# A change to a kernel

A Trainium2 kernel in raw Bass. Each change is traced through the code before it is run; then its result is given, and at the end why.

## The inputs

From the reference program:

~~~python
kernel_name = 'mk_xattn_ffn_d1_seqx_r4_5dd2bf'
~~~

The reference program's inputs, by name, type and shape:

~~~text
x: float32 [4, 1024, 256]
ctx_1024: float32 [4, 154, 256]
L0_xattn_Wq: float32 [256, 256]
L0_xattn_bq: float32 [256]
L0_xattn_Wk: float32 [256, 256]
L0_xattn_bk: float32 [256]
L0_xattn_Wv: float32 [256, 256]
L0_xattn_bv: float32 [256]
L0_xattn_Wo: float32 [256, 256]
L0_xattn_bo: float32 [256]
L0_ffn_router_w: float32 [256, 8]
L0_ffn_router_b: float32 [8]
L0_ffn_expert_up: float32 [8, 1024, 256]
L0_ffn_expert_down: float32 [8, 256, 1024]
~~~

## The kernel

This version passes the check below. Parts that the changes do not touch are left out, as marked.

~~~python
from contextlib import ExitStack
import concourse.bass as bass
from concourse import mybir
P = 128
B, S, D = 4, 1024, 256
SK = 154
H, HD = 16, 16
E, F = 8, 1024
DC = D // P
TOKENS = B * S
TILES = TOKENS // P
PAIRS = TILES // 2
BATCH_TILES = S // P
# ... lines 14 to 16 left out
COLS = H * SK
CHUNKS = -(-COLS // P)
PADDED = CHUNKS * P
GROUPS = [(c, o, n) for c in range(DC) for o, n in ((0, 3), (3, 3), (6, 2))]
SLOTS = 3
TURNS = CHUNKS // 4
VH = HD + 1
VCOLS = 3 * 2 * VH
KREST = SK - P
DOWN_AT = DC * F
EW = DOWN_AT + F // P * D
# ... lines 28 to 39 stand in the diff
F16 = mybir.dt.float16
BF16 = mybir.dt.bfloat16
I32 = mybir.dt.int32
ALU = mybir.AluOpType
ACT = mybir.ActivationFunctionType
# ... lines 45 to 51 stand in the diff
    for p in range(PAIRS + 2):
        late, mid, more = 0 <= p - 2 < PAIRS, 0 <= p - 1 < PAIRS, p + 1 < PAIRS
        for what, there in (("n2", late), ("at0", mid), ("x", more), ("at1", mid)):
# ... lines 55 to 71 left out
        return PJ_USE[p, what]
    return p * 5 + b + (PJ_USE[FIRST_BODY, what] - 5 * FIRST_BODY if what != "count" else PJ_USE[FIRST_BODY + 3, what] - 5 * (FIRST_BODY + 3))
def tile_there(t):
# ... lines 75 to 81 stand in the diff
        def sem(name):
            return ctx.enter_context(nc.semaphore(name))
        n2_dram = nc.dram_tensor("n2_dram", [TOKENS, D], F32, kind="Internal").ap()
# ... lines 85 to 87 left out
        W = sb("W", [P, E * EW])
        Vall = W[:, EARLY * EW:EARLY * EW + B * CHUNKS * VCOLS // 2].bitcast(BF16)
        KB = W[:, (EARLY + 1) * EW:(EARLY + 1) * EW + B * COLS]
        rest = W[:, (EARLY + 1) * EW + B * COLS:E * EW]
        wk_sb = rest[:, 0:512].rearrange("p (c n) -> p c n", c=DC)
        wv_sb = rest[:, 512:1024].rearrange("p (c n) -> p c n", c=DC)
        qT = rest[:, 1024:1536].rearrange("p (c t k) -> p c t k", c=DC, t=2)
        q_odd = rest[:, 1536:1792].rearrange("p (c k) -> p c k", c=DC)
        cst = sb("cst", [P, C_ALL])
        ident = cst[:, C_ID:C_ID + P]
        tri = sb("tri", [P, P], BF16)
        ones = sb("ones", [P, P], BF16)
        sel = sb("sel", [P, 4, SELW], BF16)
        wq_sb = sb("wq_sb", [P, DC, D])
        wo_sb = sb("wo_sb", [P, DC, D])
        wr_sb = sb("wr_sb", [P, DC, E])
        bq_sb = sb("bq_sb", [P, DC])
        bk_sb = sb("bk_sb", [P, DC])
# ... lines 106 to 114 stand in the diff
        xt = sb("xt", [P, 2, D])
        xn = sb("xn", [P, 2, D])
        xnT = sb("xnT", [P, 2, DC, P])
# ... lines 118 to 121 left out
        mx = sb("mx", [P, H])
        SX = sb("SX", [P, 2, PADDED])
        hi = sb("hi", [P, PADDED], F16)
# ... lines 125 to 132 stand in the diff
        atT = sb("atT", [P, DC, P])
        xr = sb("xr", [P, 2, D])
        x2 = sb("x2", [P, 2, D])
# ... lines 136 to 138 left out
        n2 = sb("n2", [P, 2, D])
# ... lines 140 to 142 left out
        T8 = BATCH_TILES
        rt = sb("rt", [P, 8, T8, E])
        rs = sb("rs", [P, 8, T8])
        Mb = sb("Mb", [P, T8, E], BF16)
        cnt = sb("cnt", [P, E])
# ... lines 148 to 158 stand in the diff
        xgT = lo[:, 4 * D:8 * D].bitcast(F32).rearrange("p (s c k) -> p s c k", s=2, c=DC)
        hh = SX[:, :, 0:F]
        hT = SX[:, :, F:2 * F]
        y = lo[:, 0:4 * D].bitcast(F32).rearrange("p (s d) -> p s d", s=2)
        banks = ctx.enter_context(nc.psum_tensor("banks", [P, 8, 512], F32))
        SC = [banks[:, s, :] for s in range(SLOTS)]
        PT = [banks[:, 3 + s, :] for s in range(2)]
        O = banks[:, 5, :]
        TR = banks[:, 6, :]
        PJ = banks[:, 7, :]
        UP = [[banks[:, 2 * s + u, :] for u in range(2)] for s in range(2)]
        HTp = [banks[:, 4 + s, :] for s in range(2)]
        XTp = banks[:, 6, :]
        Y = banks[:, 7, :]
        cst_in_s = sem("constants_loaded")
        ctx_in = sem("context_and_wk_loaded")
        wv_in = sem("wv_loaded")
        wts_in = sem("attention_weights_loaded")
# ... lines 177 to 186 stand in the diff
        list_set = sem("list_filler_made")
        x_loaded = sem("x_loaded")
        ln1_step = sem("ln1_step")
# ... lines 190 to 209 left out
        idg_ready = sem("rows_to_gather")
        ids_ready = sem("rows_to_add")
        gathered = [sem(f"gathered{s}") for s in range(GROUP)]
# ... lines 213 to 216 left out
        added = sem("rows_added")
        META_STEPS = 11
        block = ctx.enter_context(nc.Block())
# ... lines 220 to 225 stand in the diff
            nc.sync.sem_inc(n2_stored, 32)
            sp.dma_start(ctx_sb, ctxT.rearrange("(c p) b k -> p c b k", p=P)).then_inc(ctx_in, 16)
# ... lines 228 to 236 stand in the diff
                if not isinstance(p, int) or p > 0:
# ... lines 238 to 243 stand in the diff
            sp.dma_start(bq_sb[:], bq).then_inc(wts_in, 16)
            sp.dma_start(br_sb[:], br).then_inc(wts_in, 16)
            sp.dma_start(bo_bc[:], bo.unsqueeze(0).broadcast_to([P, D])).then_inc(wts_in, 16)
            def load_xr(m, par):
                if not tile_there(m):
                    return
                if not isinstance(m, int) or m > 1:
                    sp.wait_ge(ln2_step, 2 * m - 3)
                sp.dma_start(xr[:, par, :], x_tiles[bass.ds(m, 1)].rearrange("o p d -> p (o d)")).then_inc(xr_loaded[par], 16)
            def store(m, par):
                if not tile_there(m):
                    return
                sp.wait_ge(n2_done, m + 1)
                sp.wait_ge(x2_stored, 16 * m + 32)
                sp.wait_ge(n2_stored, 16 * m + 32)
                sp.dma_start(out_rows[bass.ds(m * P, P)], x2[:, par, :]).then_inc(x2_stored, 16)
                sp.dma_start(n2_dram[bass.ds(m * P, P)], n2[:, par, :]).then_inc(n2_stored, 16)
# ... lines 261 to 271 left out
            sp.wait_ge(s_full, 6 * 2 * BATCH_TILES)
# ... lines 273 to 277 left out
            sp.wait_ge(meta_step, META_STEPS)
            sp.wait_ge(scattered, 16 * 2 * TILES + 16)
            def load_rows(g):
                if not isinstance(g, int) or g > 0:
                    sp.wait_ge(idg_ready, GROUP * (g - 1) + 1)
                for j in range(GROUP):
                    t = g * GROUP + j
# ... lines 285 to 295 stand in the diff
            nc.gpsimd.memset(eps[:], EPS).then_inc(init_done, 1)
            nc.gpsimd.memset(gate[:], 0.0).then_inc(init_done, 1)
            nc.gpsimd.sem_inc(gate_step, 1)
            nc.gpsimd.memset(filler[:, :, 0], NOBODY).then_inc(list_set, 1)
            nc.gpsimd.memset(filler[:, :, 1], 0.0).then_inc(list_set, 1)
# ... lines 301 to 312 stand in the diff
            def rstd1(p):
                pool.wait_ge(ln1_step, LN1_STEPS * p + 2)
                nc.gpsimd.tensor_tensor(rs1[:], mv1[:, :, 1], eps[:], ALU.add).then_inc(ln1_rstd, 1)
                pool.wait_ge(ln1_rstd, 2 * p + 1)
                nc.gpsimd.tensor_tensor(rs1[:], rs1[:], half_pow[:], ALU.pow).then_inc(ln1_rstd, 1)
            def residual(m, par, nth):
                pool.wait_ge(xr_loaded[par], 16 * (nth + 1))
                nc.gpsimd.tensor_tensor(xr[:, par, :], xr[:, par, :], bo_bc[:], ALU.add).then_inc(xr_ready, 1)
            def rstd2(m):
                pool.wait_ge(ln2_step, 2 * m + 2)
                nc.gpsimd.tensor_tensor(rs2[:, 0:1], mv2[:, 1:2], eps[:, 0:1], ALU.add).then_inc(ln2_rstd, 1)
                pool.wait_ge(ln2_rstd, 2 * m + 1)
                nc.gpsimd.tensor_tensor(rs2[:, 1:2], rs2[:, 0:1], half_pow[:, 0:1], ALU.pow).then_inc(ln2_rstd, 1)
            def scatter(b, part):
                pool.wait_ge(rt_step, ROUTE_STEPS * (b + 1) + 1)
                gate_op(b * 4 + part)
                for t in range(part * T8 // 4, (part + 1) * T8 // 4):
                    for k in range(2):
                        pool.indirect_dma_start(
# ... lines 332 to 337 stand in the diff
                    if par == 0 and pair_there(p + 1):
                        rstd1(p + 1)
                    if tile_there(m):
# ... lines 341 to 363 left out
            def gather(t, j, count):
                pool.wait_ge(idg_ready, t + 1)
                if not isinstance(t, int) or t >= GROUP:
                    pool.wait_ge(xt_full, t - GROUP + 1)
                gate_op(count)
                pool.indirect_dma_start(
                    out=xg[:, j, :], out_offset=None, in_=n2_dram,
                    in_offset=bass.IndirectOffsetOnAxis(ap=idg[:, j, :], axis=0)).then_inc(gathered[j], 16)
            def add_rows(t, j, count):
                pool.wait_ge(y_done, t + 1)
                pool.wait_ge(ids_ready, t + 1)
                if not isinstance(t, int) or t > 0:
                    pool.wait_ge(added, 16 * t)
                gate_op(count)
                pool.indirect_dma_start(
                    out=out_rows, out_offset=bass.IndirectOffsetOnAxis(ap=ids[:, j % 2, :], axis=0),
                    in_=y[:, j % 2, :], in_offset=None, bounds_check=TOKENS - 1, oob_is_err=False,
                    compute_op=ALU.add).then_inc(added, 16)
            for t in range(AHEAD):
                gather(t, t, 4 * B + t)
            def group(g):
                for j in range(GROUP):
                    t = g * GROUP + j
# ... lines 387 to 398 stand in the diff
            pe.wait_ge(ctx_in, 48)
            for f in range(DC):
                for h in range(2):
                    for c in range(DC):
                        last = mm(banks[:, 2 * f + h, 0:2 * SK], wk_sb[:, c, f * P:(f + 1) * P],
                                  ctx_sb[:, c, 2 * h:2 * h + 2, :], start=c == 0, stop=c == DC - 1)
# ... lines 405 to 433 stand in the diff
                for t in range(2):
                    for c in range(DC):
                        last = nc.tensor.transpose(TR[:, (2 * t + c) * P:(2 * t + c + 1) * P],
                                                   xn[:, t, c * P:(c + 1) * P], ident)
                last.then_inc(tr_full, 1)
            def project_q(tr, use):
                pe.wait_ge(tr_empty, tr + 1)
                pe.wait_ge(pj_empty, use)
                for f in range(DC):
                    for c in range(DC):
                        last = mm(PJ[:, f * 2 * P:(f + 1) * 2 * P], wq_sb[:, c, f * P:(f + 1) * P],
                                  xnT[:, :, c, :], start=c == 0, stop=c == DC - 1, skip_group_check=True)
                last.then_inc(pj_full, 1)
# ... lines 447 to 455 left out
            def turn_probs(k, par, j):
                if not tile_there(k):
                    return
                heads = min(-(-(j + 1) * 4 * P // SK), H)
# ... lines 460 to 463 left out
                for c in range(4):
                    last = nc.tensor.transpose(PT[(par + j) % 2][:, c * P:(c + 1) * P],
                                               SX[:, par, (4 * j + c) * P:(4 * j + c + 1) * P], ident)
                last.then_inc(pt_full, 1)
            def weigh(k, par, pair, j):
# ... lines 469 to 474 left out
                for c in range(4 * j, 4 * j + 4):
                    h0 = P * c // SK
                    w = VH if h0 == H - 1 else 2 * VH
                    for n, (probs, part) in enumerate(((hi, 0), (hi, 1), (hi, 2), (lo, 0), (lo, 1))):
                        at = c * VCOLS + part * 2 * VH
                        last = mm(O[:, h0 * VH:h0 * VH + w], probs[:, c * P:(c + 1) * P],
# ... lines 481 to 483 left out
            def turn_attn(m, use):
                pe.wait_ge(attn_done, m + 1)
                pe.wait_ge(tr_empty, use)
                for c in range(DC):
                    last = nc.tensor.transpose(TR[:, c * P:(c + 1) * P], attn[:, c * P:(c + 1) * P], ident)
# ... lines 489 to 495 left out
            def turn_n2(p, use):
                pe.wait_ge(n2_done, 2 * p + 2)
                pe.wait_ge(tr_empty, use)
                for par in range(2):
                    for c in range(DC):
                        last = nc.tensor.transpose(TR[:, (2 * par + c) * P:(2 * par + c + 1) * P], n2[:, par, c * P:(c + 1) * P], ident)
                last.then_inc(tr_full, 1)
            def logits(tr, use):
                pe.wait_ge(tr_empty, tr + 1)
                pe.wait_ge(pj_empty, use)
                for c in range(DC):
                    last = mm(PJ[0:E, 0:2 * P], wr_sb[:, c, :], n2T[:, c, :], start=c == 0, stop=c == DC - 1)
                last.then_inc(pj_full, 1)
            def turn_logits():
                for t in range(2):
                    last = nc.tensor.transpose(PJ[:, t * E:(t + 1) * E], lgT[:, t * P:(t + 1) * P], ident[0:E, 0:E])
                last.then_inc(pj_full, 1)
            def count_experts(b, use):
# ... lines 514 to 516 left out
                for t in range(T8):
                    last = mm(PJ[:, (t + 1) * E:(T8 + 1) * E].rearrange("p (t e) -> p t e", e=E), ones[:],
# ... lines 519 to 521 left out
            def tick(p, par, b, routes=False):
# ... lines 523 to 525 left out
                late, mid, more = pair_there(p - 2), tile_there(m), pair_there(p + 1)
# ... lines 527 to 552 left out
            def body(p, b, routes=False):
                if pair_there(p):
                    pe.wait_ge(pj_empty, pj_use(p, b, "first") if isinstance(p, int) else pj_use(p, b, "first") - 1)
                tick(p, 0, b)
                if pair_there(p):
                    pe.wait_ge(q_ready, p + 1)
# ... lines 559 to 570 stand in the diff
            with pe.Fori(0, B - 1) as b:
                with pe.Fori(0, BATCH_PAIRS - 1) as j:
                    body(b * BATCH_PAIRS + j + FIRST_BODY, b)
                body(b * BATCH_PAIRS + (FIRST_BODY + BATCH_PAIRS - 1), b, routes=True)
            for p in range(LAST_BODY + 1, PAIRS + 2):
                body(p, B - 1, routes=p == PAIRS + 1)
            pe.wait_ge(pj_empty, pj_use(PAIRS + 1, B - 1, "count") + 1)
            pe.wait_ge(meta_step, META_STEPS)
            pe.wait_ge(experts_in, 32 * E)
            def turn_tokens(t, j, g):
# ... lines 581 to 583 left out
                for c in range(DC):
                    last = nc.tensor.transpose(XTp[:, c * P:(c + 1) * P], xg[:, j, c * P:(c + 1) * P], ident)
                last.then_inc(xt_full, 1)
            def up(t, par):
# ... lines 588 to 591 left out
                for u in range(2):
                    for c in range(DC):
                        last = mm(UP[par][u], xgT[:, par, c, :], W[:, bass.ds(v + (c * F + u * 512), 512)],
                                  start=c == 0, stop=c == DC - 1)
                    last.then_inc(up_full, 1)
                return v
            def turn_hidden(t, par):
                for u in range(2):
# ... lines 600 to 602 left out
                    for c in range(4):
                        k = 4 * u + c
                        last = nc.tensor.transpose(HTp[u][:, c * P:(c + 1) * P], hh[:, par, k * P:(k + 1) * P], ident)
                    last.then_inc(ht_full, 1)
            def down(t, par):
                v = pe.value_load(exw[0:1, bass.ds(t, 1)], min_val=0, max_val=(E - 1) * EW)
                for k in range(F // P):
# ... lines 610 to 615 left out
                    last = mm(Y[:, 0:D], hT[:, par, k * P:(k + 1) * P], W[:, bass.ds(v + (DOWN_AT + k * D), D)],
                              start=k == 0, stop=k == F // P - 1)
                last.then_inc(y_full, 1)
            def step(t, j, g, turn=True, more=True):
                turn_hidden(t, j % 2)
                if more:
                    up(t + 1, (j + 1) % 2)
                if turn:
                    turn_tokens(t + 2, (j + 2) % GROUP, g + (j + 2) // GROUP)
                down(t, j % 2)
            turn_tokens(0, 0, 0)
            up(0, 0)
# ... lines 628 to 655 stand in the diff
                    act.wait_ge(pj_full, before)
                A(xnT[:], TR[:].rearrange("p (t c k) -> p t c k", t=2, c=DC), ACT.Copy).then_inc(tr_empty, 1)
            def take_q(p, pj):
                act.wait_ge(pj_full, pj + 1)
                for f in range(DC):
                    A(qT[:, f, 0, :], PJ[:, f * 2 * P:f * 2 * P + P], ACT.Identity, bias=bq_sb[:, f:f + 1])
                    last = A(q_odd[:, f, :], PJ[:, f * 2 * P + P:(f + 1) * 2 * P], ACT.Identity, bias=bq_sb[:, f:f + 1])
                last.then_inc(pj_empty, 1)
            def take_q_odd(p, made):
# ... lines 665 to 667 left out
                A(qT[:, :, 1, :], q_odd, ACT.Copy).then_inc(q_ready, 1)
            def expo(n, par, g):
# ... lines 670 to 673 left out
                for h in range(w):
                    head = c * (H // DC) + o + h
                    last = A(SX[:, par, head * SK:(head + 1) * SK], SC[g % SLOTS][:, h * SK:(h + 1) * SK], ACT.Exp,
                             bias=mx[:, head:head + 1], scale=-1.0)
                last.then_inc(exp_done, 1)
            def take_hi(k, par, j):
# ... lines 680 to 684 left out
                A(hi[:, j * 4 * P:(j + 1) * 4 * P], PT[(par + j) % 2], ACT.Copy).then_inc(hi_done, 1)
            def take_atT(tr, before):
                act.wait_ge(tr_full, tr + 1)
                act.wait_ge(pj_full, before)
                A(atT[:], TR[:, 0:D].rearrange("p (c k) -> p c k", c=DC), ACT.Copy).then_inc(tr_empty, 1)
# ... lines 690 to 693 left out
            def take_lgT(pj):
                act.wait_ge(pj_full, pj + 1)
                A(lgT[:], PJ[0:E, 0:2 * P], ACT.Identity, bias=br_sb[:, 0:1]).then_inc(pj_empty, 1)
            def take_lg(pj, b, j):
                act.wait_ge(pj_full, pj + 1)
                act.wait_ge(rt_step, ROUTE_STEPS * b + 1)
                A(Lg[:, bass.ds(j * 2 * E, 2 * E)], PJ[:, 0:2 * E], ACT.Copy).then_inc(pj_empty, 1)
            def router_exp(b):
                act.wait_ge(rt_step, ROUTE_STEPS * b + 3)
                A(rt[:, 1], rt[:, 0], ACT.Exp).then_inc(rt_exp, 1)
            def tick(p, par, b, j, routes=False):
                n = p * 2 + par
                k, m = n - 1, n - 2
                late, mid, more = pair_there(p - 2), tile_there(m), pair_there(p + 1)
# ... lines 708 to 710 left out
                for g in range(6):
# ... lines 712 to 725 left out
                        take_lg(pj_use(p, b, "lgt"), b, j)
                    if g == 5 and par == 0 and more:
                        take_xnT(tr_use(p, "x"), before)
# ... lines 729 to 736 stand in the diff
                with act.Fori(0, BATCH_PAIRS - 1) as j:
                    body(b * BATCH_PAIRS + j + FIRST_BODY, b, j)
                body(b * BATCH_PAIRS + (FIRST_BODY + BATCH_PAIRS - 1), b, BATCH_PAIRS - 1, routes=True)
# ... lines 740 to 748 left out
            def take_xgT(t, par):
# ... lines 750 to 752 left out
                A(xgT[:, par], XTp[:, 0:D].rearrange("p (c k) -> p c k", c=DC), ACT.Copy).then_inc(xt_empty, 1)
            def gelu(t, par):
                for u in range(2):
                    act.wait_ge(up_full, 2 * t + u + 1)
                    if u == 0 and (not isinstance(t, int) or t > 1):
                        act.wait_ge(ht_full, 2 * (t - 1))
                    A(hh[:, par, u * 512:(u + 1) * 512], UP[par][u], ACT.Gelu).then_inc(gelu_done, 1)
            def take_hT(t, par):
                act.wait_ge(ht_full, 2 * t + 2)
                if not isinstance(t, int) or t > 1:
                    act.wait_ge(y_full, t - 1)
                A(hT[:, par, 4 * P:8 * P], HTp[1], ACT.Copy).then_inc(ht_act, 1)
            act.wait_ge(pv_done, TURNS * TILES)
            take_xgT(0, 0)
            gelu(0, 0)
            take_xgT(1, 1)
            def step(t, par):
                take_hT(t, par)
                gelu(t + 1, 1 - par)
# ... lines 772 to 827 stand in the diff
                V.bn_stats(st1[:, 1, :], xt[:, 1, :]).then_inc(ln1_step, 1)
            def ln1_aggr(p):
                V.bn_aggr(mv1[:, 0, :], st1[:, 0, :])
                V.bn_aggr(mv1[:, 1, :], st1[:, 1, :]).then_inc(ln1_step, 1)
            def ln1_apply(p, turned):
# ... lines 833 to 835 left out
                for t in range(2):
                    last = V.tensor_scalar(xn[:, t, :], xt[:, t, :], mv1[:, t, 0:1], rs1[:, t:t + 1], ALU.subtract, ALU.mult)
                last.then_inc(ln1_step, 1)
            def take_max(n, g):
# ... lines 840 to 844 left out
                V.tensor_reduce(mx[:, h:h + w], SC[g % SLOTS][:, 0:w * SK].rearrange("p (h k) -> p h k", k=SK), AX.X, ALU.min).then_inc(s_max, 1)
            def take_lo(k, par, j):
# ... lines 847 to 851 left out
                at = slice(j * 4 * P, (j + 1) * 4 * P)
                V.tensor_tensor(lo[:, at], PT[(par + j) % 2], hi[:, at], ALU.subtract).then_inc(pt_empty, 1)
            def normalise(k, turned):
                Ov = O[:, 0:H * VH].rearrange("p (h v) -> p h v", v=VH)
                dve.wait_ge(pv_done, TURNS * (k + 1))
                V.reciprocal(rden[:], Ov[:, :, HD]).then_inc(rden_done, 1)
# ... lines 858 to 860 left out
                V.tensor_tensor(attn[:].rearrange("p (h d) -> p h d", h=H), Ov[:, :, 0:HD],
                                rden[:].unsqueeze(2).broadcast_to([P, H, HD]), ALU.mult).then_inc(attn_done, 1)
# ... lines 863 to 878 left out
            def tick(p, par, b, routes=False):
                n = p * 2 + par
                k, m = n - 1, n - 2
                more, mid = par == 0 and pair_there(p + 1), tile_there(m)
# ... lines 883 to 914 left out
            def route(b, part, lg, count):
                steps = ROUTE_AT[part]
                def link(ins):
                    nonlocal steps
                    steps += 1
                    ins.then_inc(rt_step, 1)
                    dve.wait_ge(rt_step, ROUTE_STEPS * b + steps + 1)
# ... lines 922 to 949 left out
                if part == 4:
                    dve.wait_ge(pj_full, count + 1)
                    link(V.tensor_tensor(row, PJ[:, 0:T8 * E].rearrange("p (t e) -> p t e", e=E), over_t(cnt[:]), ALU.add))
                    V.tensor_tensor(cnt[:], cnt[:], PJ[:, T8 * E:(T8 + 1) * E], ALU.add).then_inc(pj_empty, 1)
                    link(V.tensor_tensor(row, row, over_t(cst[:, C_BASE:C_BASE + E]), ALU.add))
                    dve.wait_ge(scattered, 16 * 2 * T8 * b + 16)
# ... lines 956 to 959 left out
                    for k, w in enumerate((w1, w2)):
                        V.tensor_copy(ent[:, :, k, 0], tok[:])
                        V.tensor_copy(ent[:, :, k, 1], w)
                    link(V.tensor_scalar(tok[:], tok[:], float(S), None, ALU.add))
                assert steps == (ROUTE_AT + (ROUTE_STEPS,))[part + 1], steps
# ... lines 965 to 974 stand in the diff
                with dve.Fori(0, BATCH_PAIRS - 1) as j:
                    body(b * BATCH_PAIRS + j + FIRST_BODY, b)
                body(b * BATCH_PAIRS + (FIRST_BODY + BATCH_PAIRS - 1), b, routes=True)
            for p in range(LAST_BODY + 1, PAIRS + 2):
                body(p, B - 1, routes=p == PAIRS + 1)
            steps = 0
            def link(ins):
                nonlocal steps
                steps += 1
# ... lines 984 to 1004 stand in the diff
            link(V.tensor_scalar(within, within, float(P), None, ALU.mult))
            link(V.scalar_tensor_tensor(off[:], expert, float(LIST), within, ALU.mult, ALU.add))
            assert steps == META_STEPS
            def rows_to_gather(t, j, g):
                dve.wait_ge(lst_loaded, 16 * GROUP * (g + 1))
                if not isinstance(g, int) or g > 0:
                    dve.wait_ge(gathered[j], 16 * g)
                V.tensor_scalar(idg[:, j, :], lst[:, bass.ds(t, 1), 0], float(TOKENS - 1), None, ALU.min).then_inc(idg_ready, 1)
            def rows_to_add(t, par):
                if not isinstance(t, int) or t > 1:
                    dve.wait_ge(added, 16 * (t - 1))
                V.tensor_scalar(ids[:, par, :], lst[:, bass.ds(t, 1), 0], 0.0, None, ALU.max).then_inc(ids_ready, 1)
            def take_hT(t, par):
                dve.wait_ge(ht_full, 2 * t + 1)
                if not isinstance(t, int) or t > 1:
                    dve.wait_ge(y_full, t - 1)
                V.tensor_copy(hT[:, par, 0:4 * P], HTp[0]).then_inc(ht_dve, 1)
            def take_y(t, par):
                dve.wait_ge(y_full, t + 1)
                if not isinstance(t, int) or t > 1:
                    dve.wait_ge(added, 16 * (t - 1))
# ... lines 1026 to 1043 stand in the diff
    from concourse.bass_utils import run_bass_kernel_spmd
    g = {k: np.asarray(v) for k, v in inputs.items()}
    cst = np.zeros((P, C_ALL), np.float32)
    p = np.arange(P)
    cst[:, C_ID:C_ID + P] = np.eye(P)
    cst[:, C_TRI:C_TRI + P] = p[:, None] < p[None, :]
    cst[:, C_HM:C_HM + H // DC] = (p[:, None] // HD == np.arange(H // DC)[None, :]) * -HD ** -0.5
# ... lines 1051 to 1064 stand in the diff
        return np.ascontiguousarray(v.reshape(DC, P).T)
    arrays = {
        "x": np.ascontiguousarray(g["x"]),
        "ctxT": np.ascontiguousarray(g["ctx_1024"].transpose(2, 0, 1)),
        "wqT": T(g["L0_xattn_Wq"]), "bq": cols(g["L0_xattn_bq"]),
        "wkT": T(g["L0_xattn_Wk"]), "bk": cols(g["L0_xattn_bk"]),
# ... lines 1071 to 1082 left out
~~~

## The check

Each version is built for the chip and then run in the instruction-level simulator with its race detector on. The run must end, and the outputs must be finite and agree with the reference within bounds. A version can fail by a data race, a semaphore race, a deadlock, NaN or inf, wrong values, a read of memory that it has not written, or a refusal by the build. The simulator fills memory that was never written with NaN and refuses most reads of bytes that still belong to an earlier tile. The race detector takes semaphore waits and drains, with what follows from them, as order. Queue order serves between TensorE's matmuls and transposes, except in the row-tile case below; on another engine it does not order a compute instruction's write after an earlier compute instruction's read, whatever the distance. It also counts as data races, when nothing orders them, two engines on one PSUM bank and 32-partition quadrant, reads included; two matmuls from different row tiles of one tiling mode into one bank and quadrant; and two Pool instructions in which different Q7 cores both read or both write the same 16 partitions, the cores being counted from each operand's start partition. A wait on an engine's compute instruction covers its earlier compute instructions. Most reads of SBUF or PSUM bytes last written under another tensor's name are refused, padding included.

## Change 1, to the kernel above

~~~diff
--- before.py
+++ after.py
@@ -28,12 +28,14 @@
 LIST = TOKENS
 BLOCKS = 2 * TOKENS // P + E - 1
 GROUP = 4
-STEPS = -(-BLOCKS // GROUP) * GROUP
+FULL = (BLOCKS - 3) // GROUP
+TABLE = -(-BLOCKS // GROUP) * GROUP
 AHEAD = 3
+assert FULL * GROUP + AHEAD == BLOCKS
 LIST_ROWS = E * LIST + 8 * P
 NOBODY = 2.0 * TOKENS
 EARLY = 4
-C_ID, C_TRI, C_HM, C_DESC, C_BASE, C_TOK, C_J, C_M = 0, 128, 256, 264, 272, 280, 288, 288 + STEPS
+C_ID, C_TRI, C_HM, C_DESC, C_BASE, C_TOK, C_J, C_M = 0, 128, 256, 264, 272, 280, 288, 288 + TABLE
 C_ALL = C_M + 32
 SELW = 282
 F32 = mybir.dt.float32
@@ -45,7 +47,6 @@
 AX = mybir.AxisListType
 LN1_STEPS = 3
 ROUTE_STEPS = 24
-V_STEPS = 10
 ROUTE_AT = (0, 2, 5, 11, 17)
 def bank_uses():
     turned, projected = {(-1, "x"): 0}, {(-1, "q"): 0}
@@ -75,7 +76,7 @@
     return not isinstance(t, int) or 0 <= t < TILES
 def pair_there(p):
     return not isinstance(p, int) or 0 <= p < PAIRS
-def bass_xattn_moe(nc, x, ctxT, wqT, bq, wkT, bk, wvT, bv, woT, bo, wr, br, upT, dnT, cst_in, sel_in, out):
+def bass_xattn_moe(nc, x, ctxT, wqT, bq, wkT, bk, wvT, bv, woT, bo, wr, br, upT, dnT, cst_in, sel_in_dram, out):
     with ExitStack() as ctx:
         def sb(name, shape, dt=F32):
             return ctx.enter_context(nc.sbuf_tensor(name, shape, dt))
@@ -106,9 +107,8 @@
         br_sb = sb("br_sb", [E, 1])
         bo_bc = sb("bo_bc", [P, D])
         bv_bc = sb("bv_bc", [P, D])
-        v_f = sb("v_f", [P, D])
-        v_r = sb("v_r", [P, D])
-        vp = [sb("vp0", [P, 3, H, VH], BF16), sb("vp1", [KREST, 3, H, VH], BF16)]
+        vp = sb("vp", [P, 2, B, 3, H, VH], BF16)
+        bkm = sb("bkm", [P, H // DC])
         half_pow = sb("half_pow", [P, 2])
         eps = sb("eps", [P, 2])
         gate = sb("gate", [P, 2])
@@ -125,8 +125,9 @@
         lo = sb("lo", [P, PADDED], F16)
         early = SX[:].rearrange("p s n -> p (s n)")
         ctx_sb = early[:, 0:DC * B * SK].rearrange("p (c b k) -> p c b k", c=DC, b=B)
-        kT = early[:, 1232:1232 + DC * B * SK].rearrange("p (c b k) -> p c b k", c=DC, b=B)
-        sel_f = early[:, 2464:2464 + 4 * SELW].rearrange("p (a x) -> p a x", a=4)
+        sel_f = early[:, 1232:1232 + 4 * SELW].rearrange("p (a x) -> p a x", a=4)
+        v_f = hi[:, 0:8 * D].bitcast(F32).rearrange("p (s x) -> p s x", s=2)
+        v_r = lo[:, 0:8 * D].bitcast(F32).rearrange("p (s x) -> p s x", s=2)
         filler = early[:, 3600:3600 + 2 * LIST_ROWS // P].rearrange("p (n a) -> p n a", a=2)
         rden = sb("rden", [P, H])
         attn = sb("attn", [P, D])
@@ -148,11 +149,11 @@
         tok = sb("tok", [P, T8])
         ent = sb("ent", [P, T8, 2, 2])
         pos = sb("pos", [P, 2, T8], I32)
-        meta = sb("meta", [1, 4, STEPS])
+        meta = sb("meta", [1, 4, TABLE])
         blk = sb("blk", [1, 4, E])
-        exw = sb("exw", [1, STEPS], I32)
-        off = sb("off", [1, STEPS], I32)
-        lst = sb("lst", [P, STEPS, 2])
+        exw = sb("exw", [1, TABLE], I32)
+        off = sb("off", [1, TABLE], I32)
+        lst = sb("lst", [P, TABLE, 2])
         idg = sb("idg", [P, GROUP, 1], I32)
         ids = sb("ids", [P, 2, 1], I32)
         xg = hi[:, 0:GROUP * 2 * D].bitcast(F32).rearrange("p (s d) -> p s d", s=GROUP)
@@ -177,10 +178,12 @@
         experts_in = sem("experts_loaded")
         init_done = sem("constants_made")
         k_ps = sem("k_in_psum")
-        kT_done = sem("kT_done")
-        KB_done = sem("KB_done")
+        bias_done = sem("key_biases_masked")
+        KB_act, KB_dve = sem("keys_by_act"), sem("keys_by_dve")
         v_ps = sem("v_in_psum")
-        v_step = sem("value_parts_step")
+        v_add, v_sub, v_last = sem("values_whole"), sem("values_less_first_part"), sem("third_parts")
+        v_p0, v_p1 = sem("first_parts"), sem("second_parts")
+        sel_in, sel_made = sem("row_picks_loaded"), sem("row_picks_made")
         vsel_ps = sem("chunk_values_in_psum")
         vst_a = sem("chunk_values_by_act")
         vst_d = sem("chunk_values_by_dve")
@@ -220,6 +223,14 @@
         def load_expert(engine, e):
             engine.dma_start(W[:, e * EW:e * EW + DOWN_AT].rearrange("p (c f) -> p c f", c=DC), upT[e].rearrange("(c p) f -> p c f", p=P)).then_inc(experts_in, 16)
             engine.dma_start(W[:, e * EW + DOWN_AT:(e + 1) * EW].rearrange("p (k d) -> p k d", d=D), dnT[e].rearrange("(k p) d -> p k d", p=P)).then_inc(experts_in, 16)
+        KBv = KB.rearrange("p (b c h k) -> p b c h k", b=B, c=DC, k=SK)
+        Vallv = Vall.rearrange("p (b x) -> p b x", b=B)
+        def keys_in_psum(f):
+            return banks[:, 2 * f:2 * f + 2, 0:2 * SK].rearrange("p h (b k) -> p h b k", b=2)
+        def part(b, a):
+            return vp[:, :, b, a, :, 0:HD]
+        def heads(v):
+            return v.rearrange("p (w h d) -> p w h d", w=2, h=H)
         @block.sync
         def _(sp):
             nc.sync.sem_inc(x2_stored, 32)
@@ -228,9 +239,6 @@
             sp.dma_start(wk_sb, wkT.rearrange("(c p) n -> p c n", p=P)).then_inc(ctx_in, 16)
             sp.dma_start(bk_sb[:], bk).then_inc(ctx_in, 16)
             sp.dma_start(cst[:], cst_in).then_inc(cst_in_s, 16)
-            sp.dma_start(sel_f, sel_in).then_inc(cst_in_s, 16)
-            sp.dma_start(wv_sb, wvT.rearrange("(c p) n -> p c n", p=P)).then_inc(wv_in, 16)
-            sp.dma_start(bv_bc[:], bv.unsqueeze(0).broadcast_to([P, D])).then_inc(wv_in, 16)
             def load_x(p):
                 if not pair_there(p):
                     return
@@ -238,6 +246,9 @@
                     sp.wait_ge(ln1_step, LN1_STEPS * p)
                 sp.dma_start(xt[:], x_tiles[bass.ds(p * 2, 2)].rearrange("t p d -> p t d")).then_inc(x_loaded, 16)
             load_x(0)
+            sp.dma_start(wv_sb, wvT.rearrange("(c p) n -> p c n", p=P)).then_inc(wv_in, 16)
+            sp.dma_start(bv_bc[:], bv.unsqueeze(0).broadcast_to([P, D])).then_inc(wv_in, 16)
+            sp.dma_start(sel_f, sel_in_dram).then_inc(sel_in, 16)
             sp.dma_start(wq_sb[:], wqT.rearrange("(c p) n -> p c n", p=P)).then_inc(wts_in, 16)
             sp.dma_start(wo_sb[:], woT.rearrange("(c p) n -> p c n", p=P)).then_inc(wts_in, 16)
             sp.dma_start(wr_sb[:], wr.rearrange("(c p) n -> p c n", p=P)).then_inc(wts_in, 16)
@@ -285,11 +296,11 @@
                     v = sp.value_load(off[0:1, bass.ds(t, 1)], min_val=0, max_val=LIST_ROWS - P)
                     sp.dma_start(lst[:, bass.ds(t, 1), :].rearrange("p o a -> p (o a)"), list_dram[bass.ds(v, P)]).then_inc(lst_loaded, 16)
             load_rows(0)
-            with sp.Fori(1, STEPS // GROUP) as g:
+            with sp.Fori(1, TABLE // GROUP) as g:
                 load_rows(g)
             sp.wait_ge(x2_stored, 16 * (TILES + 2))
             sp.wait_ge(n2_stored, 16 * (TILES + 2))
-            sp.wait_ge(added, 16 * STEPS)
+            sp.wait_ge(added, 16 * BLOCKS)
         @block.gpsimd
         def _(pool):
             nc.gpsimd.memset(half_pow[:], -0.5).then_inc(init_done, 1)
@@ -301,12 +312,7 @@
             pool.wait_ge(list_set, 2)
             pool.dma_start(list_dram.rearrange("(p n) a -> p n a", p=P), filler).then_inc(scattered, 16)
             pool.wait_ge(scattered, 16)
-            pool.wait_ge(KB_done, 16)
-            pool.wait_ge(v_ps, 2 * B)
-            nc.gpsimd.memset(SX[:, 1, COLS:PADDED], 0.0).then_inc(init_done, 1)
-            nc.gpsimd.memset(SX[:, 0, COLS:PADDED], 0.0).then_inc(init_done, 1)
-            pool.wait_ge(init_done, 5)
-            pool.wait_ge(wts_in, 96)
+            pool.wait_ge(init_done, 3)
             def gate_op(nth):
                 pool.wait_ge(gate_step, nth + 1)
                 nc.gpsimd.tensor_tensor(gate[:, 1:2], gate[:, 0:1], gate[:, 0:1], ALU.add).then_inc(gate_step, 1)
@@ -332,6 +338,12 @@
                             out=list_dram, out_offset=bass.IndirectOffsetOnAxis(ap=pos[:, k, t:t + 1], axis=0),
                             in_=ent[:, t, k, :], in_offset=None).then_inc(scattered, 16)
             rstd1(0)
+            pool.wait_ge(sel_made, 1)
+            pool.wait_ge(v_ps, 2 * B)
+            nc.gpsimd.memset(SX[:, 1, COLS:PADDED], 0.0).then_inc(init_done, 1)
+            nc.gpsimd.memset(SX[:, 0, COLS:PADDED], 0.0).then_inc(init_done, 1)
+            pool.wait_ge(init_done, 5)
+            pool.wait_ge(wts_in, 96)
             def body(p, routed=None, parts=()):
                 for par in range(2):
                     m = p * 2 - 2 + par
@@ -387,12 +399,10 @@
                     gather(t + AHEAD, (j + AHEAD) % GROUP, 4 * B + AHEAD + 2 * t)
                     add_rows(t, j, 4 * B + AHEAD + 2 * t + 1)
             group(0)
-            with pool.Fori(1, STEPS // GROUP - 1) as g:
+            with pool.Fori(1, FULL) as g:
                 group(g)
-            t = STEPS - GROUP
-            gather(t + AHEAD, AHEAD, 4 * B + AHEAD + 2 * t)
-            for j in range(GROUP):
-                add_rows(t + j, j, 4 * B + AHEAD + 2 * t + 1 + j)
+            for t in range(FULL * GROUP, BLOCKS):
+                add_rows(t, t % GROUP, 4 * B + t + BLOCKS)
         @block.tensor
         def _(pe):
             mm = nc.tensor.matmul
@@ -405,29 +415,27 @@
                     last.then_inc(k_ps, 1)
             pe.wait_ge(wv_in, 32)
             for b in range(B):
-                for kb, n in ((0, P), (1, KREST)):
+                for kb in range(2):
                     for c in range(DC):
-                        last = mm(banks[0:n, 4 + b, kb * D:(kb + 1) * D], ctx_sb[:, c, b, kb * P:kb * P + n],
+                        last = mm(banks[:, 4 + b, kb * D:(kb + 1) * D], ctx_sb[:, c, b, kb * KREST:kb * KREST + P],
                                   wv_sb[:, c, :], start=c == 0, stop=c == DC - 1)
                     last.then_inc(v_ps, 1)
-            for b in range(B):
-                pe.wait_ge(v_step, V_STEPS * (b + 1))
-                if b == 0:
-                    pe.wait_ge(kT_done, 4)
-                else:
-                    pe.wait_ge(vst_a, 2 * b)
-                    pe.wait_ge(vst_d, 2 * b)
+            def pick_values():
+                pe.wait_ge(v_last, B)
+                pe.wait_ge(sel_made, 1)
+                pe.wait_ge(KB_act, H // 2)
+                pe.wait_ge(KB_dve, H // 2)
                 for c in range(CHUNKS):
+                    if c >= 4:
+                        pe.wait_ge(vst_a if c % 2 == 0 else vst_d, c // 2 - 1)
                     h0, k0 = divmod(P * c, SK)
                     for slot in range(2):
                         h = min(h0 + slot, H - 1)
-                        o = banks[:, c // 5, (c % 5) * VCOLS:(c % 5 + 1) * VCOLS].rearrange(
-                            "p (a s v) -> p a s v", a=3, s=2)[:, :, slot, :]
-                        for kb, n in ((0, P), (1, KREST)):
-                            last = mm(o, sel[0:n, 2 * kb + slot, k0:k0 + P], vp[kb][:, :, h, :],
-                                      start=kb == 0 and slot == 0 and c % 5 == 0, stop=kb == 1, skip_group_check=True)
-                    if c % 5 == 4:
-                        last.then_inc(vsel_ps, 1)
+                        o = banks[:, c % 4, 0:B * VCOLS].rearrange("p (b a s v) -> p b a s v", b=B, a=3, s=2)[:, :, :, slot, :]
+                        for kb in range(2):
+                            last = mm(o, sel[:, 2 * kb + slot, k0:k0 + P], vp[:, kb, :, :, h, :],
+                                      start=kb == 0 and slot == 0, stop=kb == 1, skip_group_check=True)
+                    last.then_inc(vsel_ps, 1)
             def turn_x(p, use):
                 pe.wait_ge(ln1_step, LN1_STEPS * (p + 1))
                 pe.wait_ge(tr_empty, use)
@@ -559,12 +567,13 @@
                 tick(p, 1, b, routes)
             pe.wait_ge(wts_in, 96)
             pe.wait_ge(cst_in_s, 32)
+            pe.wait_ge(v_add, B)
             turn_x(0, 0)
             project_q(0, 0)
+            pick_values()
             pe.wait_ge(pj_empty, 1)
-            pe.wait_ge(KB_done, 16)
-            pe.wait_ge(vst_a, 2 * B)
-            pe.wait_ge(vst_d, 2 * B)
+            pe.wait_ge(vst_a, CHUNKS // 2)
+            pe.wait_ge(vst_d, CHUNKS // 2)
             pe.wait_ge(init_done, 5)
             for p in range(FIRST_BODY):
                 body(p, 0)
@@ -628,28 +637,14 @@
             turn_tokens(1, 1, 0)
             for j in range(GROUP):
                 step(j, j, 0)
-            with pe.Fori(1, STEPS // GROUP - 1) as g:
+            with pe.Fori(1, FULL) as g:
                 for j in range(GROUP):
                     step(g * GROUP + j, j, g)
-            for j in range(GROUP):
-                step(STEPS - GROUP + j, j, STEPS // GROUP - 1, turn=j < GROUP - 2, more=j < GROUP - 1)
+            for t in range(FULL * GROUP, BLOCKS):
+                step(t, t % GROUP, FULL, turn=t + 2 < BLOCKS, more=t + 1 < BLOCKS)
         @block.scalar
         def _(act):
             A = nc.scalar.activation
-            for e in range(EARLY):
-                load_expert(act, e)
-            act.wait_ge(ctx_in, 48)
-            for f in range(DC):
-                for h in range(2):
-                    act.wait_ge(k_ps, 2 * f + h + 1)
-                    A(kT[:, f, 2 * h:2 * h + 2, :], banks[:, 2 * f + h, 0:2 * SK].rearrange("p (b k) -> p b k", b=2), ACT.Identity,
-                      bias=bk_sb[:, f:f + 1]).then_inc(kT_done, 1)
-            for b in range(B):
-                for g in range(2):
-                    act.wait_ge(vsel_ps, 4 * b + g + 1)
-                    at = (b * CHUNKS + g * 5) * VCOLS
-                    A(Vall[:, at:at + 5 * VCOLS], banks[:, g, 0:5 * VCOLS], ACT.Copy).then_inc(vst_a, 1)
-            act.wait_ge(wts_in, 96)
             def take_xnT(tr, before):
                 act.wait_ge(tr_full, tr + 1)
                 if before is not None:
@@ -729,8 +724,26 @@
             def body(p, b, j, routes=False):
                 tick(p, 0, b, j)
                 tick(p, 1, b, j, routes)
+            act.wait_ge(bias_done, 1)
+            act.wait_ge(k_ps, 2)
+            for h in range(H // DC):
+                A(KBv[:, :, 0, h, :].rearrange("p (a b) k -> p a b k", a=2), keys_in_psum(0), ACT.Identity, bias=bkm[:, h:h + 1],
+                  scale=cst[:, C_HM + h:C_HM + h + 1]).then_inc(KB_act, 1)
+            for b in range(B + 1):
+                if b < B:
+                    act.wait_ge(v_add, b + 1)
+                    A(part(b, 0), heads(v_f[:, b % 2]), ACT.Copy).then_inc(v_p0, 1)
+                if b > 0:
+                    act.wait_ge(v_sub, b)
+                    A(part(b - 1, 1), heads(v_r[:, (b - 1) % 2]), ACT.Copy).then_inc(v_p1, 1)
+            act.wait_ge(wts_in, 96)
+            for e in range(EARLY):
+                load_expert(act, e)
             take_xnT(0, None)
             take_q(0, 0)
+            for c in range(0, CHUNKS, 2):
+                act.wait_ge(vsel_ps, c + 1)
+                A(Vallv[:, :, c * VCOLS:(c + 1) * VCOLS], banks[:, c % 4, 0:B * VCOLS].rearrange("p (b x) -> p b x", b=B), ACT.Copy).then_inc(vst_a, 1)
             for p in range(FIRST_BODY):
                 body(p, 0, 0)
             with act.Fori(0, B - 1) as b:
@@ -772,56 +785,17 @@
                 take_xgT(t + 2, par)
             step(0, 0)
             step(1, 1)
-            with act.Fori(1, STEPS // 2 - 1) as s:
+            with act.Fori(1, (BLOCKS - 3) // 2) as s:
                 step(s * 2, 0)
                 step(s * 2 + 1, 1)
-            take_hT(STEPS - 2, 0)
-            gelu(STEPS - 1, 1)
-            take_hT(STEPS - 1, 1)
+            step(BLOCKS - 3, 0)
+            take_hT(BLOCKS - 2, 1)
+            gelu(BLOCKS - 1, 0)
+            take_hT(BLOCKS - 1, 0)
         @block.vector
         def _(dve):
             V = nc.vector
             V.sem_inc(rt_step, 1)
-            dve.wait_ge(cst_in_s, 32)
-            V.memset(ones[:], 1.0)
-            V.tensor_copy(tri[:], cst[:, C_TRI:C_TRI + P])
-            V.tensor_copy(sel[:], sel_f)
-            V.tensor_copy(tok[:], cst[:, C_TOK:C_TOK + T8])
-            V.memset(cnt[:], 0.0)
-            for v in vp:
-                V.memset(v[:, 0, :, HD:VH], 1.0)
-                V.memset(v[:, 1:3, :, HD:VH], 0.0)
-            dve.wait_ge(kT_done, 4)
-            KBv = KB.rearrange("p (b c h k) -> p b c h k", b=B, c=DC, k=SK)
-            for f in range(DC):
-                for h in range(H // DC):
-                    V.tensor_scalar(KBv[:, :, f, h, :], kT[:, f], cst[:, C_HM + h:C_HM + h + 1], None, ALU.mult).then_inc(KB_done, 1)
-            dve.wait_ge(wv_in, 32)
-            for b in range(B):
-                steps = V_STEPS * b
-                def link(ins):
-                    nonlocal steps
-                    steps += 1
-                    ins.then_inc(v_step, 1)
-                    dve.wait_ge(v_step, steps)
-                for kb, n in ((0, P), (1, KREST)):
-                    dve.wait_ge(v_ps, 2 * b + 2)
-                    if b > 0 and kb == 0:
-                        dve.wait_ge(vsel_ps, 4 * b)
-                    part = [vp[kb][0:n, a, :, 0:HD] for a in range(3)]
-                    whole = v_f[0:n, :].rearrange("p (h d) -> p h d", h=H)
-                    rest = v_r[0:n, :].rearrange("p (h d) -> p h d", h=H)
-                    link(V.tensor_tensor(v_f[0:n, :], banks[0:n, 4 + b, kb * D:(kb + 1) * D], bv_bc[0:n, :], ALU.add))
-                    link(V.tensor_copy(part[0], whole))
-                    link(V.tensor_tensor(rest, whole, part[0], ALU.subtract))
-                    link(V.tensor_copy(part[1], rest))
-                    link(V.tensor_tensor(part[2], rest, part[1], ALU.subtract))
-                for g in range(2, 4):
-                    dve.wait_ge(vsel_ps, 4 * b + g + 1)
-                    at = (b * CHUNKS + g * 5) * VCOLS
-                    V.tensor_copy(Vall[:, at:at + 5 * VCOLS], banks[:, g, 0:5 * VCOLS]).then_inc(vst_d, 1)
-            dve.wait_ge(wts_in, 96)
-            dve.wait_ge(init_done, 5)
             def ln1_stats(p):
                 dve.wait_ge(x_loaded, 16 * p + 16)
                 V.bn_stats(st1[:, 0, :], xt[:, 0, :])
@@ -965,10 +939,48 @@
             def sums_waited():
                 V.tensor_tensor(spare[:], eps[:, 0:1], eps[:, 0:1], ALU.add)
             ln1_sums_waited = ln2_sums_waited = sums_waited
+            V.memset(ones[:], 1.0)
+            V.memset(cnt[:], 0.0)
+            for w in range(2):
+                V.memset(vp[:, w, :, 0, :, HD:VH], 1.0)
+                V.memset(vp[:, w, :, 1, :, HD:VH], 0.0)
+                V.memset(vp[:, w, :, 2, :, HD:VH], 0.0)
+            dve.wait_ge(cst_in_s, 16)
+            dve.wait_ge(ctx_in, 48)
+            mask = cst[:, C_HM:C_HM + H // DC]
+            V.tensor_scalar(bkm[:], mask, bk_sb[:, 0:1], None, ALU.mult).then_inc(bias_done, 1)
+            V.tensor_copy(tri[:], cst[:, C_TRI:C_TRI + P])
+            V.tensor_copy(tok[:], cst[:, C_TOK:C_TOK + T8])
             ln1_stats(0)
             dve.wait_ge(ln1_step, 1)
             ln1_aggr(0)
+            dve.wait_ge(k_ps, 2 * DC)
+            for h in range(H // DC):
+                V.tensor_scalar(KBv[:, :, 1, h, :].rearrange("p (a b) k -> p a b k", a=2), keys_in_psum(1),
+                                bk_sb[:, 1:2], mask[:, h:h + 1], ALU.add, ALU.mult).then_inc(KB_dve, 1)
             ln1_apply(0, None)
+            dve.wait_ge(sel_in, 16)
+            V.tensor_copy(sel[:], sel_f).then_inc(sel_made, 1)
+            dve.wait_ge(wv_in, 32)
+            for b in range(B + 2):
+                if b < B:
+                    dve.wait_ge(v_ps, 2 * b + 2)
+                    if b > 1:
+                        dve.wait_ge(v_sub, b - 1)
+                    V.tensor_tensor(v_f[:, b % 2].rearrange("p (w d) -> p w d", w=2), banks[:, 4 + b, :].rearrange("p (w d) -> p w d", w=2),
+                                    bv_bc[:].unsqueeze(1).broadcast_to([P, 2, D]), ALU.add).then_inc(v_add, 1)
+                if 0 < b <= B:
+                    dve.wait_ge(v_p0, b)
+                    if b > 2:
+                        dve.wait_ge(v_last, b - 2)
+                    V.tensor_tensor(heads(v_r[:, (b - 1) % 2]), heads(v_f[:, (b - 1) % 2]), part(b - 1, 0), ALU.subtract).then_inc(v_sub, 1)
+                if b > 1:
+                    dve.wait_ge(v_p1, b - 1)
+                    V.tensor_tensor(part(b - 2, 2), heads(v_r[:, b % 2]), part(b - 2, 1), ALU.subtract).then_inc(v_last, 1)
+            for c in range(1, CHUNKS, 2):
+                dve.wait_ge(vsel_ps, c + 1)
+                V.tensor_copy(Vallv[:, :, c * VCOLS:(c + 1) * VCOLS], banks[:, c % 4, 0:B * VCOLS].rearrange("p (b x) -> p b x", b=B)).then_inc(vst_d, 1)
+            dve.wait_ge(init_done, 5)
             for p in range(FIRST_BODY):
                 body(p, 0)
             with dve.Fori(0, B - 1) as b:
@@ -984,21 +996,21 @@
                 ins.then_inc(meta_step, 1)
                 dve.wait_ge(meta_step, steps)
             row0 = SX[0:1, 0, :]
-            past = row0[:, 0:STEPS * (E - 1)].rearrange("p (j e) -> p j e", e=E - 1)
-            past_n = row0[:, 512:512 + STEPS * (E - 1)].rearrange("p (j e) -> p j e", e=E - 1)
+            past = row0[:, 0:TABLE * (E - 1)].rearrange("p (j e) -> p j e", e=E - 1)
+            past_n = row0[:, 512:512 + TABLE * (E - 1)].rearrange("p (j e) -> p j e", e=E - 1)
             over = row0[:, 1024:1024 + E * 32].rearrange("p (e m) -> p e m", e=E)
             blocks, ends, unit = (blk[0:1, a, :] for a in range(3))
             expert, start, within = (meta[0:1, a, :] for a in range(3))
-            js = cst[0:1, C_J:C_J + STEPS]
+            js = cst[0:1, C_J:C_J + TABLE]
             V.memset(unit, 1.0)
             link(V.tensor_tensor(over, cnt[0:1, :].unsqueeze(2).broadcast_to([1, E, 32]),
                                  cst[0:1, C_M:C_M + 32].unsqueeze(1).broadcast_to([1, E, 32]), ALU.is_gt))
             link(V.tensor_reduce(blocks, over, AX.X, ALU.add))
             link(V.tensor_tensor_scan(ends, unit, blocks, 0.0, ALU.mult, ALU.add))
-            link(V.tensor_tensor(past, js.unsqueeze(2).broadcast_to([1, STEPS, E - 1]),
-                                 ends[:, 0:E - 1].unsqueeze(1).broadcast_to([1, STEPS, E - 1]), ALU.is_ge))
+            link(V.tensor_tensor(past, js.unsqueeze(2).broadcast_to([1, TABLE, E - 1]),
+                                 ends[:, 0:E - 1].unsqueeze(1).broadcast_to([1, TABLE, E - 1]), ALU.is_ge))
             link(V.tensor_reduce(expert, past, AX.X, ALU.add))
-            link(V.tensor_tensor(past_n, past, blocks[:, 0:E - 1].unsqueeze(1).broadcast_to([1, STEPS, E - 1]), ALU.mult))
+            link(V.tensor_tensor(past_n, past, blocks[:, 0:E - 1].unsqueeze(1).broadcast_to([1, TABLE, E - 1]), ALU.mult))
             link(V.tensor_reduce(start, past_n, AX.X, ALU.add))
             link(V.tensor_scalar(exw[:], expert, float(EW), None, ALU.mult))
             link(V.tensor_tensor(within, js, start, ALU.subtract))
@@ -1026,18 +1038,20 @@
                 V.tensor_scalar(y[:, par, :], Y[:, 0:D], lst[:, bass.ds(t, 1), 1], None, ALU.mult).then_inc(y_done, 1)
             for t in range(AHEAD):
                 rows_to_gather(t, t, 0)
-            def group(g, more=True):
+            def group(g):
                 for j in range(GROUP):
                     t = g * GROUP + j
-                    if more or j + AHEAD < GROUP:
-                        rows_to_gather(t + AHEAD, (j + AHEAD) % GROUP, g + (j + AHEAD) // GROUP)
+                    rows_to_gather(t + AHEAD, (j + AHEAD) % GROUP, g + (j + AHEAD) // GROUP)
                     take_hT(t, j % 2)
                     rows_to_add(t, j % 2)
                     take_y(t, j % 2)
             group(0)
-            with dve.Fori(1, STEPS // GROUP - 1) as g:
+            with dve.Fori(1, FULL) as g:
                 group(g)
-            group(STEPS // GROUP - 1, more=False)
+            for t in range(FULL * GROUP, BLOCKS):
+                take_hT(t, t % 2)
+                rows_to_add(t, t % 2)
+                take_y(t, t % 2)
 def kernel(**inputs):
     import numpy as np
     import concourse.bacc as bacc
@@ -1051,14 +1065,14 @@
     cst[:, C_DESC:C_DESC + E] = E - np.arange(E)
     cst[:, C_BASE:C_BASE + E] = LIST * np.arange(E)
     cst[:, C_TOK:C_TOK + BATCH_TILES] = P * np.arange(BATCH_TILES)[None, :] + p[:, None]
-    cst[:, C_J:C_J + STEPS] = np.arange(STEPS)
+    cst[:, C_J:C_J + TABLE] = np.arange(TABLE)
     cst[:, C_M:C_M + 32] = P * np.arange(32)
     xs = np.arange(SELW)
     sel = np.zeros((P, 4, SELW), np.float32)
     for kb in range(2):
         for slot in range(2):
-            sel[:, 2 * kb + slot] = (kb * P + p)[:, None] == xs[None, :] - slot * SK
-    sel[KREST:, 2:] = 0
+            sel[:, 2 * kb + slot] = (kb * KREST + p)[:, None] == xs[None, :] - slot * SK
+    sel[:P - KREST, 2:] = 0
     def T(a):
         return np.ascontiguousarray(np.swapaxes(a, -1, -2))
     def cols(v):
~~~

### Trace

1. Inventory, in diff order.
- Constants: `STEPS` becomes `TABLE`, plus `FULL` and an assert; `V_STEPS` goes.
- Signature: the DRAM parameter `sel_in` becomes `sel_in_dram`.
- SBUF: one `vp` for both key windows and all batches; `bkm` is new; `kT` goes; `sel_f` moves to columns 1232 on; `v_f` and `v_r` move into `hi` and `lo`.
- Semaphores: `bias_done`, `KB_act`/`KB_dve`, `v_add`, `v_sub`, `v_last`, `v_p0`, `v_p1`, `sel_in` and `sel_made` replace `kT_done`, `KB_done` and `v_step`.
- Sync: the `sel_f`, `wv` and `bv` loads move after `load_x(0)`; `sel_f` now raises `sel_in`; loop bounds change.
- Pool: the `SX` pad memsets move after `rstd1(0)`; the tail is rewritten.
- PE: the second value window becomes 26..153; `pick_values` uses banks 0-3; there is a new wait before `turn_x`.
- ACT: keys for half 0, value parts 0 and 1, even chunks.
- DVE: keys for half 1, value sums, third parts, odd chunks; tail.
- Host: `sel` for window 1 is shifted.

2. Constants. `BLOCKS` = 2*4096/128 + 7 = 71. `FULL` = 68//4 = 17, and 17*4+3 = 71, so the assert holds. `TABLE` = 72, which equals the old `STEPS`, so `C_M` stays 360 and the table shapes are unchanged.

3. SBUF regions. `ctx_sb` takes columns 0..1231 and `sel_f` 1232..2359. `filler` takes 3600..4127 (LIST_ROWS 33792, 264*2 = 528). The pads are 2464..2559 and 5024..5119. None overlap. `v_f` needs 2048 fp16 of the 2560 in `hi`, giving 2 slots of 512 fp32; `lo` is the same. `Vall` takes 4080 of the 4096 words of its expert slot. All of it fits.

4. Do the early keys race? `keys_in_psum(0)` is banks 0 and 1, read by ACT after `act.wait_ge(k_ps, 2)`. `keys_in_psum(1)` is banks 2 and 3, read by DVE after `k_ps` reaches 4. PE meanwhile writes banks 4-7 for values. The engines sit on different banks, so there is no conflict. ACT reads `bkm` after `bias_done`, and DVE's constants come after `cst_in_s` 16 and `ctx_in` 48.

5. Values pipeline by hand.
- b=0: DVE waits `v_ps` 2, writes `v_f[0]`, and `v_add`=1. ACT then writes part 0 and `v_p0`=1.
- b=1: DVE writes `v_f[1]`, waits `v_p0` 1, writes `v_r[0]`, and `v_sub`=1. ACT writes part 1 of batch 0, and `v_p1`=1.
- b=2: DVE waits `v_sub` 1, rewrites `v_f[0]` (ACT's read is covered through `v_p0` 1 before that subtract), writes `v_r[1]` for batch 1, then waits `v_p1` 1 and gives `v_last`=1.
- b=3: rewriting `v_r[0]` waits `v_last` 1, which covers both the DVE and ACT reads of the old contents.
- b=5: `v_p1` 4 gives `v_last`=4.
No cycle appears here, and each overwrite has a wait. DVE reads bank 4+b only after PE has finished that bank.

6. Operand shapes. `part(b, a)` has window, head and value dimensions after the partition, three in all. The `pick_values` output is 4*3*17 = 204 columns in a 408-column region of one 2 KiB bank. `start` falls only on the first matmul of each chunk, clearing that bank's bits; the Trainium skill's PSUM page says a matmul without it then overwrites where the bits are clear. Slot 1 (`start` false) therefore overwrites and its second matmul adds. The window-1 rows start at key 26, and `sel[:P - KREST, 2:] = 0` removes keys 26..127, leaving 128..153 once. The arithmetic is right.

7. Chunk bank reuse. At c=4 PE waits `vst_a` >= 1 (chunk 0 out of bank 0); at c=5, `vst_d` >= 1; at c=19, `vst_d` >= 8, i.e. chunk 15 out of bank 3. The counts match.

8. Moved loads and their waits. Who still waits on `cst_in_s`? Before, two loads raised it:
`sp.dma_start(cst[:], cst_in).then_inc(cst_in_s, 16)` and `sp.dma_start(sel_f, sel_in).then_inc(cst_in_s, 16)`, a total of 32. The second is removed, and its replacement is `sp.dma_start(sel_f, sel_in_dram).then_inc(sel_in, 16)`. DVE's wait was lowered to `dve.wait_ge(cst_in_s, 16)`. On PE, the context lines of the same hunk that adds `v_add` keep
`pe.wait_ge(wts_in, 96)` followed by `pe.wait_ge(cst_in_s, 32)`.

9. Could another increment supply the missing 16? The sync block's start is printed in full up to `load_xr`, and only the `cst` load raises `cst_in_s`. The Pool, ACT and DVE prologues contain none; `load_expert` raises `experts_in`. Sync lines 261-271 and 273-277 are left out; they follow the startup loads, and in the old version the total of 32 was already met by the two printed loads. On the printed lines, `cst_in_s` ends at 16.

10. Consequence. PE finishes the keys and values, passes `wts_in` at 96 (six loads of 16), and stops at `cst_in_s` 32. `turn_x(0, 0)` never issues, so `tr_full` stays down and ACT stops in `take_xnT(0, None)`. `vsel_ps` never rises, so DVE stops at the first odd chunk. Pool and sync then starve on later steps. No engine can raise the count.

11. Could anything fail before this? Pool's pad memsets wait on `sel_made` and `v_ps` 8, and their columns are disjoint from `sel_f`. `rstd1(0)` follows `init_done` 3 and `ln1_step` 2. ACT issues expert loads 0-3 into columns below `Vall`. The renamed DRAM parameter's call site is left out. Nothing printed fails sooner.

12. Tails, briefly. Pool's `gate_op` count in the tail is `4 * B + t + BLOCKS`. After 17 groups the next count is 16+3+2*68 = 155, and at t=68 the expression gives 16+68+71 = 155. That agrees. ACT's loop covers steps 2..67, then 68, then 69 and 70, with matching parities. Sync waits on `added` 16*71, which is consistent.

13. Weighing. The one fault found is certain on every schedule: PE's wait for 32 on a semaphore that now reaches only 16. The data movement around it looks ordered, so the forecast is a hang early in the run, just before the first transpose of x.

Verdict before the run: it deadlocks (chance of passing: 3 in 100).

### Result

The version deadlocked.

~~~text
DeadlockException: Deadlock detected!
simulate(): machine quiescent with 37 timeline(s) still parked — deadlock:
  core 0 I-1200: parked on SemWait { wait: SyncWait { sync_type: semaphore, id: 100, ant_name: Some("constants_loaded"), wait_mode: sem_ge_imm, wait_value: Some(32), wait_reg: None }, receive_overhead_ns: 12 }
  core 0 I-487: parked on SemWait { wait: SyncWait { sync_type: semaphore, id: 123, ant_name: Some("ln1_step"), wait_mode: sem_ge_imm, wait_value: Some(5), wait_reg: None }, receive_overhead_ns: 35 }
  core 0 I-6301: parked on SemWait { wait: SyncWait { sync_type: semaphore, id: 126, ant_name: Some("turned_in_psum"), wait_mode: sem_ge_imm, wait_value: Some(1), wait_reg: None }, receive_overhead_ns: 8 }
[cut]
~~~

## Trying a fix

Steps 8 to 10 found this fault. I-1200 is parked on `constants_loaded`, the name of `cst_in_s`, at 32, PE's unchanged wait; printed loads reach 16. The `ln1_step` 5 and `turned_in_psum` 1 waits are likely Pool and ACT starving. The message is cut; no other printed wait repeats the slip.

~~~diff
--- before.py
+++ after.py
@@ -567,5 +567,5 @@
                 tick(p, 1, b, routes)
             pe.wait_ge(wts_in, 96)
-            pe.wait_ge(cst_in_s, 32)
+            pe.wait_ge(cst_in_s, 16)
             pe.wait_ge(v_add, B)
             turn_x(0, 0)
~~~

The `cst` load alone raises the semaphore to 16, which is all that `ident` needs; `sel` has its own order through `sel_made`. The risk is a fault hidden behind the stop: the chunk copies, the reuse of `hi` and `lo`, or the 71-block tails. Their printed counts agree, with 10 chunk copies on each engine and bank reads ordered before rewrites, so a pass is likely, though left-out lines remain unchecked. Chance of passing: 84 in 100.

The patched version passed the check.

The pass confirms that 16 suffices for PE and that no fault hidden behind the stop fails the check; the patched version was not run on a chip. The patch cures the fault and gives up nothing: the row picks keep their own order through `sel_made`. The reading of the Pool and ACT waits was rightly given as likely, since it rests partly on left-out lines.

## Why change 1 failed

A wait needs increments that add up to its value, as the code shows. Before the change both startup loads raised `cst_in_s`, so 16 + 16 met PE's wait. The Trainium skill's page on debugging hangs lists unsatisfiable semaphore waits as a cause, so a chip would hang too (not run).

The trace in hindsight. The forecast was right, and by the real cause. Steps 8 and 9 decided it, and both hold. Recounted and holding: `FULL` 17, the 4080 words of `Vall`, the chunk waits 1 and 8, the gate count 155 and six weight loads giving 96.

Step 9 rested partly on left-out sync lines adding nothing to `cst_in_s`; the deadlock at that wait, and the pass once only its value was lowered, bear this out. Step 11 left the call site of the renamed parameter open; the build accepted it. The patched version changes only the wait, so the orderings in steps 4 to 7 and the tails in step 12 also passed the simulator.

To carry over. When a change moves a load's increment to another semaphore, recount the old semaphore's total and check every remaining wait on it, on every engine, against that total.
